# A change to a kernel

A Trainium2 kernel in raw Bass. Each change is traced through the code before it is run; then its result is given, and at the end why.

## The inputs

From the reference program:

~~~python
kernel_name = 'mk_adj_preln_d4_adj_256_09f4ef'
~~~

The reference program's inputs, by name, type and shape:

~~~text
x: float32 [2708, 256]
adj: float32 [2708, 2708]
L0_gnn_Wm: float32 [256, 256]
L0_gnn_al: float32 [64]
L0_gnn_ar: float32 [64]
L1_gnn_gat_W: float32 [3, 256, 256]
L1_gnn_gat_a: float32 [3, 512, 1]
L1_gnn_edge_Wih: float32 [768, 256]
L1_gnn_edge_Whh: float32 [768, 256]
L1_gnn_edge_bih: float32 [768]
L1_gnn_edge_bhh: float32 [768]
L1_gnn_node_Wih: float32 [768, 256]
L1_gnn_node_Whh: float32 [768, 256]
L1_gnn_node_bih: float32 [768]
L1_gnn_node_bhh: float32 [768]
L2_gnn_W: float32 [256, 512]
L3_gnn_W: float32 [256, 256]
L3_gnn_B: float32 [256]
~~~

## The kernel

This version passes the check below. Parts that the changes do not touch are left out, as marked.

~~~python
from contextlib import ExitStack
import numpy as np
import concourse.bass as bass
from concourse import mybir
F32 = mybir.dt.float32
F16 = mybir.dt.float16
BF16 = mybir.dt.bfloat16
FP8 = mybir.dt.float8e4
ALU = mybir.AluOpType
ACT = mybir.ActivationFunctionType
AX = mybir.AxisListType
RMAX = bass.bass_isa.ReduceOp.max
P = 128
def gnn_stack_kernel(nc, t_in, out):
    N, D = t_in["x"].shape[0], 256
    NREAL = out.shape[0]
    NT = N // P
    DC = D // P
    H0, F0 = 4, 64
    C0 = F0 + 1
    H1 = 3
    EPS = 1e-5
    TINY = 1e-30
    NEAR_ZERO = 1e-12
    SLOPE = 0.2
    G0 = [(0, 8), (8, 7), (15, 7)]
# ... lines 27 to 31 left out
    ROUND = 1.5 * 2.0 ** 23
    NORM1 = [(0, 15), (15, NT)]
    NORM2 = [(0, 11), (11, 18), (18, NT)]
    NORM_LAG = 3
    HW_EARLY = 17
    NRING = 5
    NMASK = 29
    MASKED = -240.0
    QUARTER = NT * P // 2
    assert N == NT * P and DC == 2
    with ExitStack() as ctx:
        def sb(name, shape, dt=F32):
            return ctx.enter_context(nc.sbuf_tensor(name, shape, dt))
        sems = {}
        def sem(name):
            if name not in sems:
                sems[name] = ctx.enter_context(nc.semaphore(name))
            return sems[name]
        AT = sb("AT", [P, NT, N], FP8)
        X = sb("X", [P, NT, D])
# ... lines 52 to 55 left out
        junk = scratch[:].bitcast(BF16)
# ... lines 57 to 59 left out
        sens_count = sb("sens_count", [P, len(G0) * NT])
        sens_any = sb("sens_any", [P, 1], mybir.dt.int32)
        AR = 30298
        arena = sb("arena", [P, AR])
        PS = ctx.enter_context(nc.psum_tensor("PS", [P, 8, 512], F32))
        class Arena:
            def __init__(self):
                self.at = 0
# ... lines 68 to 85 left out
        MOV = a0.take(NT, H0, 2, 2 * C0, dt=F16, size=2)
        mask_at = a0.at
        MASK = a0.take(NMASK, 1024, dt=FP8, size=1)
        a0m = Arena()
        a0m.at = mask_at
        HTF = a0m.take(NT, H0 * C0)
        assert a0m.at <= a0.at
        ELB = a0.take(2, 1024)
        STG = a0.take(4, 1024)
        e_at = a0.at
        E = a0.take(8, 4 * C0)
        DA = a0.take(8, 4 * C0)
        a0w = Arena()
        a0w.at = e_at
        WM = a0w.take(DC, D)
        WMT = a0w.take(DC, D)
        TS = a0w.take(3, 4 * 2 * C0)
        HS = a0w.take(2, D)
        HTS = a0w.take(2, D)
        assert a0w.at <= a0.at
        ALR = a0.take(DC, 2 * H0)
        WAL = a0.take(DC, 2 * H0)
        ELR = a0.take(NT, 2 * H0)
        ELC = a0.take(NT * H0)
        NER = a0.take(NT, H0)
        COEF = a0.take(4, NT * H0)
        MX = a0.take(NT * H0)
        ELT = a0.take(P)
        RD = a0.take(8, H0)
        a1 = Arena()
        H32 = a1.take(NT, D)
        HHL = a1.take(NT, 2, D + 2, dt=F16, size=2)
        EB = a1.take(H1, N)
        ab = Arena()
        ab.at = a1.at - H1 * N
        GWT = ab.take(H1 * DC, D)
        AROW = a1.take(2, QUARTER)
        HT1 = AROW[:, 0, 0:4 * P].rearrange("p (s c) -> p s c", s=2)
        WIH = a1.take(DC, 3 * D)
        WHH = a1.take(DC, 3 * D)
        GW = a1.take(H1 * DC, D)
        gru_at = a1.at
        SH = a1.take(4 * P)
        NSS = a1.take(D)
        au = Arena()
        au.at = a1.at - D
        UP = au.take(NT, 3 * H1 + 1, dt=F16, size=2)
        HWS = a1.take(H1, 2, D + 2, dt=F16, size=2)
        TRZ = a1.take(2 * D)
        GT = a1.take(D)
        GN = a1.take(D)
        GD = TRZ[:, 0:D]
        BIAS = a1.take(4 * D, dt=BF16, size=2)
        tmp = Arena()
        tmp.at = gru_at + 4 * P + D
        BR = tmp.take(4 * D)
        BRB = tmp.take(2 * D)
        assert tmp.at <= a1.at - 2 * D
        BP = scratch[:, 0:2 * D].bitcast(BF16)
        a2 = Arena()
        HW = a2.take(2, NT, 2 * (D + 2), dt=F16, size=2)
        MB = a2.take(2, N)
        a2t_at = a2.at
        T = a2.take(NRING, 1024, dt=BF16, size=2)
        PW = a2.take(NRING, 1024, dt=BF16, size=2)
# ... lines 151 to 159 left out
        ES = a2.take(NT, D)
# ... lines 161 to 176 left out
        NEI = a3.take(D)
# ... lines 178 to 181 left out
        MSG = a4.take(NT, D)
# ... lines 183 to 186 left out
        DIST = a4.take(4, 1024)
        RCP = a4.take(2, 1024)
        WT = a4.take(3, 1024)
        DN = sb("DN", [P, NT])
        NOTI = sb("NOTI", [P, P])
        E1 = sb("E1", [P, NT, H1])
        E2 = sb("E2", [P, NT * H1])
        FR = ln[:, 0:H1, :].rearrange("p a b -> p (a b)")
# ... lines 195 to 197 left out
        ET = sb("ET", [P, P])
        ones3 = sb("ones3", [4, P], BF16)
        EP_D = nc.dram_tensor("e_rows", [NT, H1, P], F32, kind="Internal").ap()
        MN_D = nc.dram_tensor("m_rows", [NT, H1, P], F32, kind="Internal").ap()
        H_D = nc.dram_tensor("h_saved", [P, NT, D], F32, kind="Internal").ap()
        HW_D = nc.dram_tensor("hw_saved", [H1, P, NT, 2 * (D + 2)], F16, kind="Internal").ap()
        EL_D = nc.dram_tensor("el_rows", [NT, H0, P], F32, kind="Internal").ap()
        block = ctx.enter_context(nc.Block())
        adjT = t_in["adjT"].rearrange("(j p) i -> j p i", p=P)
        units0 = [(g, h) for g in range(len(G0)) for h in range(H0)]
        chunk0 = [(g, j) for g in range(len(G0)) for j in range(NT)]
        banks_before = {}
        cnt = 0
        for g, (b0, nb) in enumerate(G0):
# ... lines 212 to 216 left out
        def parts_before(q):
            return sum(len(norm_parts[i]) for i in range(q))
        def norm2_blocks(t):
            blocks = []
            for t0, t1 in NORM2[:-1]:
                per_step = 3 if t1 < NT - 6 else 4
                first = t0 + per_step * (t - t1 - NORM_LAG)
                blocks += list(range(max(first, t0), min(first + per_step, t1))) if t >= t1 + NORM_LAG else []
            return blocks
        def row_items(t):
            done = [min(2 * NT, max(0, 2 * NT * s // (NT - 1))) for s in (t - 1, t)]
            return [divmod(i, 2) for i in range(*done)]
        units1 = [(h, g) for h in range(H1) for g in range(len(G0))]
        def layer3_needed(eng):
            eng.wait_ge(sem("flag"), 1)
            return eng.value_load(sens_any[0:1, 0:1], min_val=0, max_val=1)
        def link_on(eng, name):
            s = sem(name)
            state = [0]
            def link(ins):
                state[0] += 1
                ins.then_inc(s, 1)
                eng.wait_ge(s, state[0])
            return link
        @block.sync
        def _(sp):
# ... lines 243 to 246 left out
            def load_chunk(n):
                g, j = chunk0[n]
                b0, nb = G0[g]
                if n >= 4:
                    sp.wait_ge(sem("stg_used"), n - 3)
                    sp.wait_ge(sem("checked"), n - 3)
                sp.dma_start(STG[:, n % 4, 0:nb * P], adjT[j, :, b0 * P:(b0 + nb) * P]
                             ).then_inc(sem(f"stg{n % 4}"), 16)
            def load_el(n):
                g, h = units0[n]
                b0, nb = G0[g]
                if n >= 2:
                    sp.wait_ge(sem("masks_built"), (n - 1) * NT)
                sp.dma_start(ELB[:, n % 2, 0:nb * P].rearrange("p (k q) -> p k q", q=P),
                             EL_D[b0:b0 + nb, h, :].partition_broadcast(P)).then_inc(sem(f"elb{n % 2}"), 16)
# ... lines 262 to 265 left out
            sp.wait_ge(sem("el_rows"), 16)
            load_el(0)
            load_el(1)
            for q in range(4):
                for n in range(NT + 11 * q, NT + 11 * (q + 1)):
                    load_chunk(n)
                load_el(2 + q)
            for n in range(6, len(units0)):
                load_el(n)
            sp.dma_start(A1[:], t_in["gat_a"]).then_inc(sem("w1"), 16)
            sp.dma_start(DN[:], t_in["diag"]).then_inc(sem("dn"), 16)
            sp.wait_ge(sem("bank_full"), banks_before[(len(G0) - 1, H0)] + G0[-1][1])
            sp.dma_start(GWT.rearrange("p (h c) d -> p h c d", h=H1),
                         t_in["gatWT"].rearrange("h (c p) k -> p h c k", p=P)).then_inc(sem("w1"), 16)
            def load_bias(raw, rawb, ih, hh, name):
                sp.dma_start(raw[0:3, 0:3 * D], t_in[ih].partition_broadcast(3)).then_inc(sem(name), 16)
                sp.dma_start(raw[0:3, 3 * D:4 * D], t_in[hh][2 * D:3 * D].partition_broadcast(3)).then_inc(sem(name), 16)
                sp.dma_start(rawb[0:3, :], t_in[hh][0:2 * D].partition_broadcast(3)).then_inc(sem(name), 16)
# ... lines 284 to 298 left out
            def save_products(t):
                sp.wait_ge(sem("hw_lo"), H1 * (t + 1))
                sp.dma_start(HW_D[:, :, t, :].rearrange("h p c -> p h c"),
                             HWS.rearrange("p h a c -> p h (a c)")).then_inc(sem("hw_dma"), 16)
            def load_rows(t, c):
                if t >= 1:
                    sp.wait_ge(sem("rmax"), H1 * (2 * t + c - 1))
                sp.dma_start(AROW[:, c, :], t_in["adj"][t * P:(t + 1) * P, c * QUARTER:(c + 1) * QUARTER]
                             ).then_inc(sem(f"arow{c}"), 16)
            def load_products(h, t0, t1):
                sp.dma_start(HW[:, h % 2, t0:t1, :], HW_D[h, :, t0:t1, :]).then_inc(sem(f"hwb{h % 2}"), 16)
            def load_maxima(h):
                sp.dma_start(MB[:, h % 2, :].rearrange("p (t q) -> p t q", q=P),
                             MN_D[:, h, :].partition_broadcast(P)).then_inc(sem(f"mb{h % 2}"), 16)
# ... lines 313 to 332 left out
            sp.wait_ge(sem("bank_full1"), NT)
            load_products(2, 0, NT)
            load_maxima(2)
            sp.wait_ge(sem("bank_full1"), 2 * NT)
# ... lines 337 to 341 left out
            def write_out(done, before):
                for g, (b0, nb) in enumerate(G0):
                    sp.wait_ge(sem(done), before + b0 + nb)
                    last = b0 + nb == NT
                    full = nb - 1 if last else nb
                    sp.dma_start(out[b0 * P:(b0 + full) * P, :].rearrange("(t p) d -> p t d", p=P),
                                 X[:, b0:b0 + full, :]).then_inc(sem("out"), 16)
                    if last:
                        sp.dma_start(out[(NT - 1) * P:NREAL, :], X[0:NREAL - (NT - 1) * P, NT - 1, :]
                                     ).then_inc(sem("out"), 16)
                sp.wait_ge(sem("out"), 16 * (len(G0) + 1))
            with sp.If(layer3_needed(sp) == 1):
# ... lines 354 to 356 left out
                for m, (g, j) in enumerate(chunk0):
# ... lines 358 to 360 left out
                    sp.dma_start(DIST[:, m % 4, 0:nb * P], adjT[j, :, b0 * P:(b0 + nb) * P]
                                 ).then_inc(sem(f"stg{m % 4}"), 16)
                write_out("x_l3", 0)
            with sp.Else():
                write_out("x_l2", 0)
        @block.gpsimd
        def _(pool):
# ... lines 368 to 379 left out
            for t in range(NT):
                if t >= 3:
                    pool.wait_ge(sem("mov"), t - 2)
                pool.wait_ge(sem("htf"), t + 1)
                pool.tensor_tensor(TS[:, t % 3, :].rearrange("p (h b c) -> p h b c", h=H0, b=2)[:, :, 1, :],
                                   HTF[:, t, :].rearrange("p (h c) -> p h c", c=C0),
                                   COEF[:, 3, t * H0:(t + 1) * H0].unsqueeze(2).to_broadcast([P, H0, C0]),
                                   ALU.mult).then_inc(sem("t_d"), 1)
            for n, (g, h) in enumerate(units0):
                b0, nb = G0[g]
                if n == H0 + 2:
                    pool.wait_ge(sem("sens_max"), 1)
                    pool.partition_all_reduce(small[:, 21:22], small[:, 20:21], P, RMAX).then_inc(sem("sens_gmax"), 1)
                Ev = E[:, 0:nb, :]
                Dv = DA[:, 0:nb, h * C0:(h + 1) * C0]
                co = [COEF[:, q, :].rearrange("p (t h) -> p t h", h=H0)[:, b0:b0 + nb, h:h + 1].to_broadcast([P, nb, C0])
                      for q in range(2)]
# ... lines 397 to 406 left out
                if h == heads - 1:
# ... lines 408 to 413 left out
                    pool.sem_inc(sem("da_used"), 1)
            pool.wait_ge(sem("bank_full"), banks_before[(len(G0) - 1, H0)] + G0[-1][1])
            pool.memset(HHL[:, :, 0, D:D + 2], 1.0).then_inc(sem("hhl_pad"), 1)
            for t in range(NT):
# ... lines 418 to 421 left out
            def gru_tail(count, t, h_blk, trz, n, d):
                pool.wait_ge(sem("n"), count)
                link(pool.tensor_tensor(d, h_blk, n, ALU.subtract))
                link(pool.tensor_scalar(trz[:, D:2 * D], trz[:, D:2 * D], 0.5, 0.5, ALU.mult, ALU.add))
                link(pool.tensor_tensor(d, trz[:, D:2 * D], d, ALU.mult))
                link(pool.tensor_tensor(d, d, n, ALU.add))
                link(pool.tensor_scalar(d, d, DN[:, t:t + 1], 1.0, ALU.mult, ALU.mult))
                pool.tensor_tensor(X[:, t, :], X[:, t, :], d, ALU.add).then_inc(sem("gru_x"), 1)
# ... lines 430 to 439 left out
            pool.wait_ge(sem("bank_full1"), H1 * NT)
# ... lines 441 to 455 left out
        def _(act):
# ... lines 457 to 463 left out
            def norm_sqrt(q, part=0):
                t0, t1 = norm_parts[q][part]
                count = parts_before(q) + part + 1
                act.wait_ge(sem("var"), count)
                act.activation(ln[:, 1, t0:t1], ln[:, 0, t0:t1], ACT.Sqrt).then_inc(sem("sqrt"), 1)
            def norm_ready(q, part=0):
                act.wait_ge(sem("rstd"), parts_before(q) + part + 1)
            def norm_block(q, t, full, high=None):
                act.activation(full[:, t, :], X[:, t, :], ACT.Relu, bias=ln[:, 5, t:t + 1],
                               scale=ln[:, 2, t:t + 1]).then_inc(sem(f"h{q}"), 1)
                if high is not None:
                    act.activation(high[:, t, 0, 0:D], X[:, t, :], ACT.Relu, bias=ln[:, 5, t:t + 1],
                                   scale=ln[:, 2, t:t + 1]).then_inc(sem(f"hi{q}"), 1)
            norm_sqrt(0)
            norm_ready(0)
            def norm(t):
                if t >= 2:
                    act.wait_ge(sem("h_tr"), t - 1)
                act.activation(HS[:, t % 2, :], X[:, t, :], ACT.Relu, bias=ln[:, 5, t:t + 1],
                               scale=ln[:, 2, t:t + 1]).then_inc(sem("h"), 1)
            def ht_out(t):
                act.wait_ge(sem("ht_mm"), t + 1)
                act.activation(HTF[:, t, :].rearrange("p (h c) -> p h c", c=C0)[:, :, 0:F0],
                               PS[:, 2 + t % 2, 0:D].rearrange("p (h c) -> p h c", c=F0), ACT.Copy
                               ).then_inc(sem("htf"), 1)
            norm(0)
            for t in range(NT):
# ... lines 491 to 493 left out
                if t >= 2:
                    act.wait_ge(sem("ht_mm"), t - 1)
                act.activation(HTS[:, t % 2, :], PS[:, t % 2, 0:D], ACT.Copy).then_inc(sem("hT"), 1)
                if t >= 1:
                    ht_out(t - 1)
# ... lines 499 to 505 left out
                act.activation(MOV[:, t, :, 0, :], TS[:, t % 3, :].rearrange("p (h c) -> p h c", h=H0), ACT.Copy
                               ).then_inc(sem("mov_hi"), 1)
            pos = 0
            casts = list(range(NT, 3 * NT))
            for g, (b0, nb) in enumerate(G0):
                for u in range(H0 + 1):
                    if g == 0 and u < 4:
                        for n in casts[11 * u:11 * (u + 1)]:
                            gg, j = chunk0[n]
                            bb, nn = G0[gg]
                            act.wait_ge(sem(f"stg{n % 4}"), 16 * (n // 4 + 1))
                            act.activation(AT[:, j, bb * P:(bb + nn) * P], STG[:, n % 4, 0:nn * P], ACT.Copy, saturate=False
                                           ).then_inc(sem("stg_used"), 1)
                    if u == 0:
                        if g >= 1:
                            act.wait_ge(sem("da_used"), g)
# ... lines 522 to 525 left out
                    if g == 0 and u == 0:
                        act.wait_ge(sem("mov"), NT)
                    for k in range(nb):
                        act.wait_ge(sem("bank_full"), banks_before[(g, u)] + k + 1)
                        act.activation((DA if u == 0 else E)[:, k, :], PS[:, k, 0:4 * C0], ACT.Copy
                                       ).then_inc(sem("bank_free"), 1)
            def turn_mask(g, j):
                blk = AT[:, j, G0[g][0] * P:(G0[g][0] + G0[g][1]) * P]
                act.activation(blk, blk, ACT.Copy, scale=-MASKED, bias=MASKED, saturate=False).then_inc(sem("ab"), 1)
            norm_ready(1, 0)
            for t in range(NT + 1):
# ... lines 537 to 589 left out
                            act.wait_ge(sem("p_used"), m - NRING + 1)
                        act.activation(PW[:, m % NRING, 0:nb * P], T[:, m % NRING, 0:nb * P], ACT.Exp, scale=LN2
                                       ).then_inc(sem("p_exp"), 1)
# ... lines 593 to 649 left out
        def _(dve):
            link = link_on(dve, "dve_chain")
            def norm_stats(q, t):
                dve.bn_stats(stats[:, t, :], X[:, t, :]).then_inc(sem("st"), 1)
                dve.wait_ge(sem("st"), q * NT + t + 1)
                dve.bn_aggr(mv[:, t, :], stats[:, t, :]).then_inc(sem("ag"), 1)
            def norm_scales(q, part=0):
# ... lines 657 to 668 left out
                dve.scalar_tensor_tensor(out=row[5], in0=mv[:, t0:t1, 0], scalar=-1.0, in1=row[2],
                                         op0=ALU.mult, op1=ALU.mult).then_inc(sem("rstd"), 1)
            for t in range(NT):
                if t == 0:
                    dve.wait_ge(sem("x_in"), 32)
                norm_stats(0, t)
            norm_scales(0)
            def count_sensitive(n):
                nb = G0[chunk0[n][0]][1]
                if n >= 1:
                    dve.wait_ge(sem("checked"), n)
                dve.scalar_tensor_tensor(out=junk[:, 0:nb * P], in0=STG[:, n % 4, 0:nb * P], scalar=1.0,
                                         in1=STG[:, n % 4, 0:nb * P], op0=ALU.is_lt, op1=ALU.logical_and,
                                         accum_out=sens_count[:, n:n + 1]).then_inc(sem("checked"), 1)
            dve.wait_ge(sem("rstd"), 1)
            for t in range(8):
                nb = G0[0][1]
                dve.wait_ge(sem(f"stg{t % 4}"), 16 * (t // 4 + 1))
                dve.tensor_copy(AT[:, t, 0:nb * P], STG[:, t % 4, 0:nb * P], saturate=False).then_inc(sem("stg_used"), 1)
                count_sensitive(t)
            dve.wait_ge(sem("wal_mm"), 1)
            dve.tensor_copy(WAL, PS[:, 4, 0:2 * DC * H0].rearrange("p (c n) -> p c n", c=DC)).then_inc(sem("wal"), 1)
            for t in range(8, NT):
                nb = G0[0][1]
                dve.wait_ge(sem(f"stg{t % 4}"), 16 * (t // 4 + 1))
                dve.tensor_copy(AT[:, t, 0:nb * P], STG[:, t % 4, 0:nb * P], saturate=False).then_inc(sem("stg_used"), 1)
                count_sensitive(t)
            dve.wait_ge(sem("ht_mm"), NT)
# ... lines 697 to 703 left out
            CO = [COEF[:, q, :].rearrange("p (t h) -> p t h", h=H0) for q in range(4)]
# ... lines 705 to 714 left out
            def low_part(t):
                dve.wait_ge(sem("mov_hi"), t + 1)
                dve.tensor_tensor(MOV[:, t, :, 1, :], TS[:, t % 3, :].rearrange("p (h c) -> p h c", h=H0),
                                  MOV[:, t, :, 0, :], ALU.subtract).then_inc(sem("mov"), 1)
            for t in range(NT):
                if t >= 3:
                    dve.wait_ge(sem("mov"), t - 2)
                dve.wait_ge(sem("htf"), t + 1)
                dve.tensor_tensor(TS[:, t % 3, :].rearrange("p (h b c) -> p h b c", h=H0, b=2)[:, :, 0, :],
# ... lines 724 to 728 left out
            low_part(NT - 1)
            dve.wait_ge(sem("mov"), NT)
            dve.wait_ge(sem("t_d"), NT)
            def reciprocals(g, heads):
                dve.wait_ge(sem("e_used"), g * H0 + heads)
                RDg = RD[:, 0:G0[g][1], 0:heads]
                link(dve.tensor_scalar(RDg, DA[:, 0:G0[g][1], :].rearrange("p k (h c) -> p k h c", c=C0)
                                       [:, :, 0:heads, F0], TINY, None, ALU.max))
                dve.reciprocal(RDg, RDg).then_inc(sem("rden0"), 1)
            for n, (g, h) in enumerate(units0):
                b0, nb = G0[g]
                dve.wait_ge(sem(f"elb{n % 2}"), 16 * (n // 2 + 1))
                for j in range(NT):
                    m = n * NT + j
                    if g >= 1 and h == 0:
                        dve.wait_ge(sem("stg_used"), g * NT + j + 1)
                    if g == 0 and h == 0 and j == 0:
                        dve.wait_ge(sem("stg_used"), NT)
                    if m >= NMASK:
                        n_old, j_old = divmod(m - NMASK, NT)
                        g_old, h_old = units0[n_old]
                        if j_old < NT - 1:
                            dve.wait_ge(sem("mask_used"), n_old * (NT - 1) + j_old + 1)
                        else:
                            dve.wait_ge(sem("bank_full"), banks_before[(g_old, h_old + 1)] + G0[g_old][1])
                    dve.scalar_tensor_tensor(out=MASK[:, m % NMASK, 0:nb * P], in0=ELB[:, n % 2, 0:nb * P],
                                             scalar=NER[:, j, h:h + 1], in1=AT[:, j, b0 * P:(b0 + nb) * P],
                                             op0=ALU.is_gt, op1=ALU.mult, saturate=False).then_inc(sem("masks_built"), 1)
                    if n == len(units0) - 1 and 3 <= j < 3 + NORM1[0][1]:
                        if j == 3:
                            dve.wait_ge(sem("da_used"), len(G0) - 1)
                        norm_stats(1, j - 3)
                    if g == 0 and j % 2 == 1:
                        nn = NT + h * NT // 2 + j // 2
                        dve.wait_ge(sem(f"stg{nn % 4}"), 16 * (nn // 4 + 1))
                        count_sensitive(nn)
                if n == H0:
                    dve.wait_ge(sem("checked"), len(chunk0))
                    dve.tensor_reduce(small[:, 20:21], sens_count[:], AX.X, ALU.max).then_inc(sem("sens_max"), 1)
                if n == H0 + 3:
                    dve.wait_ge(sem("sens_gmax"), 1)
                    dve.tensor_scalar(sens_any[:], small[:, 21:22], 0.0, None, ALU.is_gt).then_inc(sem("flag"), 1)
                if h == 0 and g >= 1:
                    reciprocals(g - 1, H0)
            norm_scales(1, 0)
            reciprocals(len(G0) - 1, H0 - 1)
            dve.wait_ge(sem("bank_full"), banks_before[(len(G0) - 1, 1)])
            for t in range(NT):
                blk = AT[:, t, t * P:(t + 1) * P]
                dve.tensor_tensor(blk, blk, NOTI[:], ALU.mult, saturate=False).then_inc(sem("diag0"), 1)
            g, h = units0[-1]
            b0, nb = G0[g]
# ... lines 781 to 793 left out
            link(dve.tensor_tensor(Xh, Xh, Dv[:, :, 0:F0], ALU.add))
            dve.wait_ge(sem("da_used"), len(G0))
            dve.sem_inc(sem("x_l0"), 1)
            dve.wait_ge(sem("u_mm"), 1)
# ... lines 798 to 806 left out
            def bias_sum(br, brb, loaded, count):
                dve.wait_ge(sem(loaded), count)
                link(dve.tensor_tensor(br[0:3, 0:2 * D], br[0:3, 0:2 * D], brb[0:3, :], ALU.add))
            def bias_part(k, br, bp, bias):
                link(dve.tensor_copy(bp[0:3, :], br[0:3, :]))
                if k < 2:
                    link(dve.tensor_tensor(br[0:3, :], br[0:3, :], bp[0:3, :], ALU.subtract))
                if k == 0:
                    ins = dve.tensor_scalar(bias[0:3, :], bp[0:3, :], ident[0:3, 0:1], None, ALU.mult)
                else:
                    ins = dve.scalar_tensor_tensor(out=bias[0:3, :], in0=bp[0:3, :], scalar=ident[0:3, k:k + 1],
                                                   in1=bias[0:3, :], op0=ALU.mult, op1=ALU.add)
                link(ins)
# ... lines 820 to 853 left out
            def row_max(t, c):
                dve.wait_ge(sem(f"arow{c}"), 16 * (t + 1))
                if t // (NT // 2) == c:
                    dve.wait_ge(sem("row_diag"), t + 1)
                for h in range(H1):
                    if t + c + h > 0:
                        dve.wait_ge(sem("rmax"), H1 * (2 * t + c) + h)
                    dve.tensor_tensor_reduce(junk, AROW[:, c, :],
                                             EB[:, h, c * QUARTER:(c + 1) * QUARTER], 1.0, 0.0, ALU.mult, ALU.max,
                                             M2[:, t, c, h:h + 1]).then_inc(sem("rmax"), 1)
            def gru_new(count, t, trz, gt):
                dve.wait_ge(sem("trz"), count)
                dve.wait_ge(sem("nb_mm"), count)
                if count >= 2:
                    dve.wait_ge(sem("n"), count - 1)
                nb_bank = PS[:, 3 + t % 2, :]
                link(dve.scalar_tensor_tensor(out=gt, in0=trz[:, 0:D], scalar=1.0, in1=nb_bank[:, D:2 * D],
                                              op0=ALU.add, op1=ALU.mult))
                dve.scalar_tensor_tensor(out=gt, in0=gt, scalar=0.5, in1=nb_bank[:, 0:D],
                                         op0=ALU.mult, op1=ALU.add).then_inc(sem("u"), 1)
# ... lines 874 to 892 left out
            def denominators(h, t0, t1, loads):
                dve.wait_ge(sem(f"hwb{h % 2}"), 16 * loads)
                w = HW[:, h % 2, t0:t1, :]
                f = FRv[:, t0:t1, h:h + 1]
                link(dve.tensor_copy(w[:, :, D:D + 1], f))
                dve.tensor_tensor(w[:, :, 2 * D + 2:2 * D + 3], f, w[:, :, D:D + 1], ALU.subtract
                                  ).then_inc(sem("hw_f"), 1)
            def attention_out(n):
                h, g = units1[n]
                b0, nb = G0[g]
                for k0 in range(0, nb, 4):
                    k1 = min(k0 + 4, nb)
                    dve.wait_ge(sem("bank_full1"), h * NT + b0 + k1)
                    link(dve.tensor_scalar(ln[:, 3, k0:k1], PS[:, k0:k1, D], TINY, float(H1), ALU.max, ALU.mult))
                    link(dve.reciprocal(ln[:, 4, k0:k1], ln[:, 3, k0:k1]))
                    for k in range(k0, k1):
                        if h == 0:
                            ins = dve.tensor_scalar(ES[:, b0 + k, :], PS[:, k, 0:D], ln[:, 4, k:k + 1], None, ALU.mult)
                        else:
                            ins = dve.scalar_tensor_tensor(out=ES[:, b0 + k, :], in0=PS[:, k, 0:D],
                                                           scalar=ln[:, 4, k:k + 1], in1=ES[:, b0 + k, :],
                                                           op0=ALU.mult, op1=ALU.add)
                        ins.then_inc(sem("es_done"), 1)
            m = 0
            for n, (h, g) in enumerate(units1):
# ... lines 918 to 923 left out
                for j in range(NT):
                    if m >= NRING:
                        dve.wait_ge(sem("p_exp"), m - NRING + 1)
                    dve.scalar_tensor_tensor(out=T[:, m % NRING, 0:nb * P], in0=MB[:, h % 2, b0 * P:(b0 + nb) * P],
                                             scalar=E1[:, j, h:h + 1], in1=AT[:, j, b0 * P:(b0 + nb) * P],
                                             op0=ALU.add, op1=ALU.min).then_inc(sem("t_built"), 1)
                    if n == 0 and j == 3:
                        denominators(0, HW_EARLY, NT, 2)
# ... lines 932 to 934 left out
                        bias_sum(BR2, BRB2, "bn", 48)
                    if n == 7 and j in (7, 11, 15):
                        bias_part((j - 7) // 4, BR2, BP2, BIAS2)
                    if j == 2 and n >= 1:
                        attention_out(n - 1)
                    m += 1
            attention_out(len(units1) - 1)
            dve.sem_inc(sem("bias_n"), 1)
            dve.wait_ge(sem("p_used"), H1 * len(G0) * NT)
            def low_half(t):
                dve.wait_ge(sem("h2"), t + 1)
                dve.wait_ge(sem("hi2"), t + 1)
                dve.tensor_tensor(HHL2[:, t, 1, 0:D], H2[:, t, :], HHL2[:, t, 0, 0:D], ALU.subtract
                                  ).then_inc(sem("lo2"), 1)
            for t in range(NT + 1):
                if t < NT:
                    link(dve.tensor_scalar(AT[:, t, :], AT[:, t, :], 0.0, None, ALU.is_equal, saturate=False))
                    blk = AT[:, t, t * P:(t + 1) * P]
                    dve.scalar_tensor_tensor(out=blk, in0=ident[:], scalar=DN[:, t:t + 1], in1=blk, op0=ALU.mult,
                                             op1=ALU.add, saturate=False).then_inc(sem("at_back"), 1)
                if t >= 1:
                    gru_new(NT + t, t - 1, TRZ2, GT2)
# ... lines 957 to 990 left out
                def weights(m, nb):
                    dve.wait_ge(sem("sens"), m + 1)
                    if m >= 3:
                        dve.wait_ge(sem("w_used"), m - 2)
                    dve.scalar_tensor_tensor(out=WT[:, m % 3, 0:nb * P], in0=DIST[:, m % 4, 0:nb * P], scalar=1.0,
                                             in1=RCP[:, m % 2, 0:nb * P], op0=ALU.is_lt, op1=ALU.mult
                                             ).then_inc(sem("w_built"), 1)
# ... lines 998 to 1017 left out
        def _(pe):
# ... lines 1019 to 1025 left out
            def transposes(t):
                pe.wait_ge(sem("h"), t + 1)
                if t >= 2:
                    pe.wait_ge(sem("hT"), t - 1)
                for c in range(DC):
                    ins = pe.transpose(PS[:, t % 2, c * P:(c + 1) * P], HS[:, t % 2, c * P:(c + 1) * P], ident[:])
                ins.then_inc(sem("h_tr"), 1)
# ... lines 1033 to 1048 left out
            pe.wait_ge(sem("elc"), 1)
            pe.transpose(PS[0:NT * H0, 6, 0:P], ELC, ident[:]).then_inc(sem("elT_mm"), 1)
            pe.wait_ge(sem("el_t"), 1)
            pe.wait_ge(sem("mov"), NT)
            for g, (b0, nb) in enumerate(G0):
                for j in range(NT):
                    pe.wait_ge(sem("stg_used"), g * NT + j + 1)
                    for k in range(nb):
                        if j == 0 and g >= 1:
                            pe.wait_ge(sem("bank_free"), min(banks_before[(g, 0)], banks_before[(g, 0)] - G0[g - 1][1] + k + 1))
                        for q in range(2):
                            ins = pe.matmul(PS[:, k, 0:4 * C0], AT[:, j, (b0 + k) * P:(b0 + k + 1) * P],
                                            MOV[:, j, :, q, C0:2 * C0], start=(j == 0 and q == 0),
                                            stop=(j == NT - 1 and q == 1))
                        if j == NT - 1:
                            ins.then_inc(sem("bank_full"), 1)
                for h in range(H0):
                    n = g * H0 + h
                    for j in range(NT):
                        m = n * NT + j
                        pe.wait_ge(sem("masks_built"), m + 1)
                        for k in range(nb):
                            if j == 0:
                                pe.wait_ge(sem("bank_free"), banks_before[(g, h)] + k + 1)
                            ins = pe.matmul(PS[:, k, 0:4 * C0], MASK[:, m % NMASK, k * P:(k + 1) * P],
                                            MOV[:, j, h, :, :].rearrange("p q c -> p (q c)"), start=(j == 0), stop=(j == NT - 1))
                            if j == NT - 1:
                                ins.then_inc(sem("bank_full"), 1)
                        if j < NT - 1:
                            ins.then_inc(sem("mask_used"), 1)
            pe.wait_ge(sem("w1"), 32)
            pe.wait_ge(sem("bank_free"), banks_before[(len(G0) - 1, H0)] + G0[-1][1])
            for kc in range(DC):
                for h in range(H1):
# ... lines 1083 to 1086 left out
            def h1_transposes(t):
                pe.wait_ge(sem("h1"), t + 1)
                if t >= 2:
                    pe.wait_ge(sem("h1T"), t - 1)
                for c in range(DC):
                    ins = pe.transpose(PS[:, t % 2, c * P:(c + 1) * P], H32[:, t, c * P:(c + 1) * P], ident[:])
                ins.then_inc(sem("h1_tr"), 1)
# ... lines 1094 to 1163 left out
            pe.wait_ge(sem("mt"), 1)
            pe.wait_ge(sem("hw_lo"), H1 * NT)
            pe.wait_ge(sem("u"), NT)
            m = 0
            for h in range(H1):
                pe.wait_ge(sem("hw_f"), [1, 3, 4][h])
                for g, (b0, nb) in enumerate(G0):
                    for j in range(NT):
                        pe.wait_ge(sem("p_exp"), m + 1)
                        if m == HW_EARLY:
                            pe.wait_ge(sem("hw_f"), 2)
                        for k in range(nb):
                            if j == 0 and (h, g) != (0, 0):
                                nb_old = G0[g - 1][1]
                                pe.wait_ge(sem("es_done"), h * NT + b0 - nb_old + min(k + 1, nb_old))
                            weights, w = PW[:, m % NRING, k * P:(k + 1) * P], HW[:, h % 2, j, :]
                            pe.matmul(PS[:, k, 0:D + 1], weights, w[:, 0:D + 1], start=(j == 0), stop=False)
                            ins = pe.matmul(PS[:, k, 0:D + 1], weights, w[:, D + 2:2 * D + 3], start=False,
                                            stop=(j == NT - 1))
                            if j == NT - 1:
                                ins.then_inc(sem("bank_full1"), 1)
                            elif k == nb - 1:
                                ins.then_inc(sem("p_used"), 1)
                        if j == NT - 1:
                            pe.wait_ge(sem("bank_full1"), h * NT + b0 + nb)
                            pe.sem_inc(sem("p_used"), 1)
                        m += 1
            pe.wait_ge(sem("wn"), 32)
            pe.wait_ge(sem("h_back"), 16)
            def node_transposes(t):
                if t >= 2:
                    pe.wait_ge(sem("sh"), NT + t - 1)
                bank = 0 if t % 2 == 0 else 5
                for c in range(DC):
                    pe.transpose(PS[:, bank, c * P:(c + 1) * P], ES[:, t, c * P:(c + 1) * P], ident[:])
                for c in range(DC):
                    ins = pe.transpose(PS[:, bank, (DC + c) * P:(DC + c + 1) * P], H32B[:, t, c * P:(c + 1) * P], ident[:])
                ins.then_inc(sem("tb"), 1)
# ... lines 1202 to 1242 left out
                def h3_transposes(t):
                    pe.wait_ge(sem("h3"), t + 1)
                    if t >= 2:
                        pe.wait_ge(sem("h3T"), t - 1)
                    for c in range(DC):
                        ins = pe.transpose(PS[:, t % 2, c * P:(c + 1) * P], H3[:, t, c * P:(c + 1) * P], ident[:])
                    ins.then_inc(sem("h3_tr"), 1)
# ... lines 1250 to 1281 left out
def kernel(**inputs):
# ... lines 1283 to 1288 left out
    def padded_to(a, rows, cols):
        out = _np.zeros((rows, cols), a.dtype)
        out[:a.shape[0], :a.shape[1]] = a
        return out
# ... lines 1293 to 1319 left out
    t_in = {k: nc.dram_tensor(f"in_{k}", v.shape, _mybir.dt.from_np(v.dtype), kind="ExternalInput").ap()
            for k, v in arrays.items()}
    out = nc.dram_tensor("out", (n, a["x"].shape[1]), _mybir.dt.float32, kind="ExternalOutput").ap()
# ... lines 1323 to 1326 left out
~~~

## The check

Each version is built for the chip and then run in the instruction-level simulator with its race detector on. The run must end, and the outputs must be finite and agree with the reference within bounds. A version can fail by a data race, a semaphore race, a deadlock, NaN or inf, wrong values, a read of memory that it has not written, or a refusal by the build. The simulator fills memory that was never written with NaN and refuses most reads of bytes that still belong to an earlier tile. The race detector takes semaphore waits and drains, with what follows from them, as order. Queue order serves between TensorE's matmuls and transposes, except in the row-tile case below; on another engine it does not order a compute instruction's write after an earlier compute instruction's read, whatever the distance. It also counts as data races, when nothing orders them, two engines on one PSUM bank and 32-partition quadrant, reads included; two matmuls from different row tiles of one tiling mode into one bank and quadrant; and two Pool instructions in which different Q7 cores both read or both write the same 16 partitions, the cores being counted from each operand's start partition. A wait on an engine's compute instruction covers its earlier compute instructions. Most reads of SBUF or PSUM bytes last written under another tensor's name are refused, padding included.

## Change 1, to the kernel above

~~~diff
--- before.py
+++ after.py
@@ -223,6 +223,15 @@
                 first = t0 + per_step * (t - t1 - NORM_LAG)
                 blocks += list(range(max(first, t0), min(first + per_step, t1))) if t >= t1 + NORM_LAG else []
             return blocks
+        casts_before = {}
+        n = NT
+        for g, counts in enumerate([(8, 4, 5, 3, 2), (8, 4, 4, 3, 3)]):
+            for u, c in enumerate(counts):
+                casts_before[(g, u)] = list(range(n, n + c))
+                n += c
+        assert n == len(chunk0)
+        def rounds(size):
+            return ([list(range(size))] + [[j] for j in range(size, NT - size)] + [list(range(NT - size, NT))])
         def row_items(t):
             done = [min(2 * NT, max(0, 2 * NT * s // (NT - 1))) for s in (t - 1, t)]
             return [divmod(i, 2) for i in range(*done)]
@@ -247,9 +256,11 @@
             def load_chunk(n):
                 g, j = chunk0[n]
                 b0, nb = G0[g]
-                if n >= 4:
+                if 4 <= n < NT + 4:
                     sp.wait_ge(sem("stg_used"), n - 3)
                     sp.wait_ge(sem("checked"), n - 3)
+                if n >= NT + 4:
+                    sp.wait_ge(sem("summed"), n - 3 - NT)
                 sp.dma_start(STG[:, n % 4, 0:nb * P], adjT[j, :, b0 * P:(b0 + nb) * P]
                              ).then_inc(sem(f"stg{n % 4}"), 16)
             def load_el(n):
@@ -266,12 +277,14 @@
             sp.wait_ge(sem("el_rows"), 16)
             load_el(0)
             load_el(1)
-            for q in range(4):
-                for n in range(NT + 11 * q, NT + 11 * (q + 1)):
-                    load_chunk(n)
-                load_el(2 + q)
-            for n in range(6, len(units0)):
-                load_el(n)
+            for g in range(len(G0) - 1):
+                for u in range(H0 + 1):
+                    for n in casts_before[(g, u)]:
+                        load_chunk(n)
+                    if u < H0:
+                        load_el(2 + g * H0 + u)
+            load_el(len(units0) - 2)
+            load_el(len(units0) - 1)
             sp.dma_start(A1[:], t_in["gat_a"]).then_inc(sem("w1"), 16)
             sp.dma_start(DN[:], t_in["diag"]).then_inc(sem("dn"), 16)
             sp.wait_ge(sem("bank_full"), banks_before[(len(G0) - 1, H0)] + G0[-1][1])
@@ -387,9 +400,13 @@
                                    ALU.mult).then_inc(sem("t_d"), 1)
             for n, (g, h) in enumerate(units0):
                 b0, nb = G0[g]
-                if n == H0 + 2:
+                if n == 2 * H0 + 2:
                     pool.wait_ge(sem("sens_max"), 1)
                     pool.partition_all_reduce(small[:, 21:22], small[:, 20:21], P, RMAX).then_inc(sem("sens_gmax"), 1)
+                for c in (casts_before.get((g, 0), []) if h == 0 else []) + casts_before.get((g, h + 1), []):
+                    v = STG[:, c % 4, 0:G0[chunk0[c][0]][1] * P]
+                    pool.wait_ge(sem("below"), c - NT + 1)
+                    pool.tensor_tensor(v, v, junk[:, 0:v.shape[1]], ALU.mult).then_inc(sem("product"), 1)
                 Ev = E[:, 0:nb, :]
                 Dv = DA[:, 0:nb, h * C0:(h + 1) * C0]
                 co = [COEF[:, q, :].rearrange("p (t h) -> p t h", h=H0)[:, b0:b0 + nb, h:h + 1].to_broadcast([P, nb, C0])
@@ -506,16 +523,28 @@
                 act.activation(MOV[:, t, :, 0, :], TS[:, t % 3, :].rearrange("p (h c) -> p h c", h=H0), ACT.Copy
                                ).then_inc(sem("mov_hi"), 1)
             pos = 0
-            casts = list(range(NT, 3 * NT))
+            def magnitudes(n):
+                v = STG[:, n % 4, 0:G0[chunk0[n][0]][1] * P]
+                act.wait_ge(sem("product"), n - NT + 1)
+                act.activation(v, v, ACT.Abs, accum_out=sens_count[:, n:n + 1]).then_inc(sem("summed"), 1)
             for g, (b0, nb) in enumerate(G0):
                 for u in range(H0 + 1):
-                    if g == 0 and u < 4:
-                        for n in casts[11 * u:11 * (u + 1)]:
-                            gg, j = chunk0[n]
-                            bb, nn = G0[gg]
-                            act.wait_ge(sem(f"stg{n % 4}"), 16 * (n // 4 + 1))
-                            act.activation(AT[:, j, bb * P:(bb + nn) * P], STG[:, n % 4, 0:nn * P], ACT.Copy, saturate=False
-                                           ).then_inc(sem("stg_used"), 1)
+                    for n in casts_before.get((g, u), []):
+                        gg, j = chunk0[n]
+                        bb, nn = G0[gg]
+                        act.wait_ge(sem(f"stg{n % 4}"), 16 * (n // 4 + 1))
+                        act.activation(AT[:, j, bb * P:(bb + nn) * P], STG[:, n % 4, 0:nn * P], ACT.Copy, saturate=False
+                                       ).then_inc(sem("stg_used"), 1)
+                        if n == NT:
+                            act.wait_ge(sem("checked"), NT)
+                        else:
+                            act.wait_ge(sem("product"), n - NT)
+                        act.activation(junk[:, 0:nn * P], STG[:, n % 4, 0:nn * P], ACT.Relu, scale=-1.0, bias=1.0
+                                       ).then_inc(sem("below"), 1)
+                        if n > NT:
+                            magnitudes(n - 1)
+                        if n == len(chunk0) - 1:
+                            magnitudes(n)
                     if u == 0:
                         if g >= 1:
                             act.wait_ge(sem("da_used"), g)
@@ -680,15 +709,9 @@
                 dve.scalar_tensor_tensor(out=junk[:, 0:nb * P], in0=STG[:, n % 4, 0:nb * P], scalar=1.0,
                                          in1=STG[:, n % 4, 0:nb * P], op0=ALU.is_lt, op1=ALU.logical_and,
                                          accum_out=sens_count[:, n:n + 1]).then_inc(sem("checked"), 1)
-            dve.wait_ge(sem("rstd"), 1)
-            for t in range(8):
-                nb = G0[0][1]
-                dve.wait_ge(sem(f"stg{t % 4}"), 16 * (t // 4 + 1))
-                dve.tensor_copy(AT[:, t, 0:nb * P], STG[:, t % 4, 0:nb * P], saturate=False).then_inc(sem("stg_used"), 1)
-                count_sensitive(t)
             dve.wait_ge(sem("wal_mm"), 1)
             dve.tensor_copy(WAL, PS[:, 4, 0:2 * DC * H0].rearrange("p (c n) -> p c n", c=DC)).then_inc(sem("wal"), 1)
-            for t in range(8, NT):
+            for t in range(NT):
                 nb = G0[0][1]
                 dve.wait_ge(sem(f"stg{t % 4}"), 16 * (t // 4 + 1))
                 dve.tensor_copy(AT[:, t, 0:nb * P], STG[:, t % 4, 0:nb * P], saturate=False).then_inc(sem("stg_used"), 1)
@@ -758,14 +781,11 @@
                         if j == 3:
                             dve.wait_ge(sem("da_used"), len(G0) - 1)
                         norm_stats(1, j - 3)
-                    if g == 0 and j % 2 == 1:
-                        nn = NT + h * NT // 2 + j // 2
-                        dve.wait_ge(sem(f"stg{nn % 4}"), 16 * (nn // 4 + 1))
-                        count_sensitive(nn)
-                if n == H0:
-                    dve.wait_ge(sem("checked"), len(chunk0))
+                if n == 2 * H0 + 1:
+                    dve.wait_ge(sem("checked"), NT)
+                    dve.wait_ge(sem("summed"), len(chunk0) - NT)
                     dve.tensor_reduce(small[:, 20:21], sens_count[:], AX.X, ALU.max).then_inc(sem("sens_max"), 1)
-                if n == H0 + 3:
+                if n == len(units0) - 1:
                     dve.wait_ge(sem("sens_gmax"), 1)
                     dve.tensor_scalar(sens_any[:], small[:, 21:22], 0.0, None, ALU.is_gt).then_inc(sem("flag"), 1)
                 if h == 0 and g >= 1:
@@ -900,8 +920,8 @@
             def attention_out(n):
                 h, g = units1[n]
                 b0, nb = G0[g]
-                for k0 in range(0, nb, 4):
-                    k1 = min(k0 + 4, nb)
+                for k0 in range(0, nb, 2):
+                    k1 = min(k0 + 2, nb)
                     dve.wait_ge(sem("bank_full1"), h * NT + b0 + k1)
                     link(dve.tensor_scalar(ln[:, 3, k0:k1], PS[:, k0:k1, D], TINY, float(H1), ALU.max, ALU.mult))
                     link(dve.reciprocal(ln[:, 4, k0:k1], ln[:, 3, k0:k1]))
@@ -935,7 +955,7 @@
                         bias_sum(BR2, BRB2, "bn", 48)
                     if n == 7 and j in (7, 11, 15):
                         bias_part((j - 7) // 4, BR2, BP2, BIAS2)
-                    if j == 2 and n >= 1:
+                    if j == 4 and n >= 1:
                         attention_out(n - 1)
                     m += 1
             attention_out(len(units1) - 1)
@@ -1049,33 +1069,35 @@
             pe.wait_ge(sem("elc"), 1)
             pe.transpose(PS[0:NT * H0, 6, 0:P], ELC, ident[:]).then_inc(sem("elT_mm"), 1)
             pe.wait_ge(sem("el_t"), 1)
-            pe.wait_ge(sem("mov"), NT)
             for g, (b0, nb) in enumerate(G0):
-                for j in range(NT):
-                    pe.wait_ge(sem("stg_used"), g * NT + j + 1)
+                for js in rounds(2):
+                    pe.wait_ge(sem("stg_used"), g * NT + js[-1] + 1)
+                    if g == 0:
+                        pe.wait_ge(sem("mov"), js[-1] + 1)
                     for k in range(nb):
-                        if j == 0 and g >= 1:
+                        if js[0] == 0 and g >= 1:
                             pe.wait_ge(sem("bank_free"), min(banks_before[(g, 0)], banks_before[(g, 0)] - G0[g - 1][1] + k + 1))
-                        for q in range(2):
-                            ins = pe.matmul(PS[:, k, 0:4 * C0], AT[:, j, (b0 + k) * P:(b0 + k + 1) * P],
-                                            MOV[:, j, :, q, C0:2 * C0], start=(j == 0 and q == 0),
-                                            stop=(j == NT - 1 and q == 1))
-                        if j == NT - 1:
+                        for j in js:
+                            for q in range(2):
+                                ins = pe.matmul(PS[:, k, 0:4 * C0], AT[:, j, (b0 + k) * P:(b0 + k + 1) * P],
+                                                MOV[:, j, :, q, C0:2 * C0], start=(j == 0 and q == 0),
+                                                stop=(j == NT - 1 and q == 1))
+                        if js[-1] == NT - 1:
                             ins.then_inc(sem("bank_full"), 1)
                 for h in range(H0):
-                    n = g * H0 + h
-                    for j in range(NT):
-                        m = n * NT + j
-                        pe.wait_ge(sem("masks_built"), m + 1)
+                    m = (g * H0 + h) * NT
+                    for js in rounds(4):
+                        pe.wait_ge(sem("masks_built"), m + js[-1] + 1)
                         for k in range(nb):
-                            if j == 0:
+                            if js[0] == 0:
                                 pe.wait_ge(sem("bank_free"), banks_before[(g, h)] + k + 1)
-                            ins = pe.matmul(PS[:, k, 0:4 * C0], MASK[:, m % NMASK, k * P:(k + 1) * P],
-                                            MOV[:, j, h, :, :].rearrange("p q c -> p (q c)"), start=(j == 0), stop=(j == NT - 1))
-                            if j == NT - 1:
-                                ins.then_inc(sem("bank_full"), 1)
-                        if j < NT - 1:
-                            ins.then_inc(sem("mask_used"), 1)
+                            for j in js:
+                                ins = pe.matmul(PS[:, k, 0:4 * C0], MASK[:, (m + j) % NMASK, k * P:(k + 1) * P],
+                                                MOV[:, j, h, :, :].rearrange("p q c -> p (q c)"), start=(j == 0), stop=(j == NT - 1))
+                                if j == NT - 1:
+                                    ins.then_inc(sem("bank_full"), 1)
+                                elif k == nb - 1:
+                                    ins.then_inc(sem("mask_used"), 1)
             pe.wait_ge(sem("w1"), 32)
             pe.wait_ge(sem("bank_free"), banks_before[(len(G0) - 1, H0)] + G0[-1][1])
             for kc in range(DC):
@@ -1164,30 +1186,30 @@
             pe.wait_ge(sem("mt"), 1)
             pe.wait_ge(sem("hw_lo"), H1 * NT)
             pe.wait_ge(sem("u"), NT)
-            m = 0
             for h in range(H1):
                 pe.wait_ge(sem("hw_f"), [1, 3, 4][h])
                 for g, (b0, nb) in enumerate(G0):
-                    for j in range(NT):
-                        pe.wait_ge(sem("p_exp"), m + 1)
-                        if m == HW_EARLY:
+                    m = (h * len(G0) + g) * NT
+                    for js in rounds(2):
+                        pe.wait_ge(sem("p_exp"), m + js[-1] + 1)
+                        if m + js[-1] == HW_EARLY:
                             pe.wait_ge(sem("hw_f"), 2)
                         for k in range(nb):
-                            if j == 0 and (h, g) != (0, 0):
+                            if js[0] == 0 and (h, g) != (0, 0):
                                 nb_old = G0[g - 1][1]
                                 pe.wait_ge(sem("es_done"), h * NT + b0 - nb_old + min(k + 1, nb_old))
-                            weights, w = PW[:, m % NRING, k * P:(k + 1) * P], HW[:, h % 2, j, :]
-                            pe.matmul(PS[:, k, 0:D + 1], weights, w[:, 0:D + 1], start=(j == 0), stop=False)
-                            ins = pe.matmul(PS[:, k, 0:D + 1], weights, w[:, D + 2:2 * D + 3], start=False,
-                                            stop=(j == NT - 1))
-                            if j == NT - 1:
-                                ins.then_inc(sem("bank_full1"), 1)
-                            elif k == nb - 1:
-                                ins.then_inc(sem("p_used"), 1)
-                        if j == NT - 1:
+                            for j in js:
+                                weights, w = PW[:, (m + j) % NRING, k * P:(k + 1) * P], HW[:, h % 2, j, :]
+                                pe.matmul(PS[:, k, 0:D + 1], weights, w[:, 0:D + 1], start=(j == 0), stop=False)
+                                ins = pe.matmul(PS[:, k, 0:D + 1], weights, w[:, D + 2:2 * D + 3], start=False,
+                                                stop=(j == NT - 1))
+                                if j == NT - 1:
+                                    ins.then_inc(sem("bank_full1"), 1)
+                                elif k == nb - 1:
+                                    ins.then_inc(sem("p_used"), 1)
+                        if js[-1] == NT - 1:
                             pe.wait_ge(sem("bank_full1"), h * NT + b0 + nb)
                             pe.sem_inc(sem("p_used"), 1)
-                        m += 1
             pe.wait_ge(sem("wn"), 32)
             pe.wait_ge(sem("h_back"), 16)
             def node_transposes(t):
~~~

### Trace

1. The hunks in order.
   - `casts_before`, `rounds`: host tables only.
   - `load_chunk`: the gate on STG reuse becomes `summed` from n = 26.
   - sp loop: order of chunk loads and `load_el`.
   - Pool: all-reduce moves to n = 10; a product over STG slot and `junk`; waits `below`, increments `product`.
   - ACT: casts spread over (g, u), plus Relu into `junk` and Abs with accumulator into `sens_count`; `below`, `summed`.
   - DVE start: the `rstd` wait goes; the WAL copy precedes all 22 casts.
   - DVE mask loop: `count_sensitive` removed; reduce at n = 9, flag at n = 11.
   - `attention_out`: groups of 2, called at j = 4.
   - PE layer 0: `mov` waited per round, `rounds(2)` and `rounds(4)`.
   - PE layer 1: `rounds(2)` over PW with NRING = 5.

2. Tables. G0 sums to NT = 22, so `len(chunk0)` is 66. Counts 8+4+5+3+2 = 22 and 8+4+4+3+3 = 22 carry n from 22 to 66, so the assert holds. `rounds(4)` is [0..3], [4]..[17], [18..21]; `rounds(2)` is [0,1], [2]..[19], [20,21]. Each covers every j once.

3. Does a load overwrite an STG slot in use? Chunk 22 is in slot 2: cast, Relu, Pool product in place, ACT Abs in place. Load 26 waits `summed` ≥ 26-3-22 = 1, the Abs of chunk 22, which waited `product` ≥ 1 and lies behind the cast and Relu. Load 65 waits 40, chunk 61, the slot's last user. Loads 22 to 25 still wait `stg_used` and `checked`, up to 22. The `stg` semaphores never have two loads outstanding on one slot.

4. Is `junk` raced? Relu for n = 22 waits `checked` ≥ 22, so the DVE writes are over. Relu for n > 22 waits `product` ≥ n-22, the product of chunk n-1. Pool reads after `below` ≥ c-22+1. Later DVE writes of `junk` follow `dve.wait_ge(sem("summed"), len(chunk0) - NT)`. A chunk needs at most 7*128 = 896 bf16 elements, below the 1408 that `row_max` already uses.

5. Are the new operands legal, and is the test equivalent? Pool's tensor_tensor takes two SBUF inputs, and STG and `junk` both start at partition 0. ACT Relu and Abs are filler in every table set, by the Trainium skill's ScalarE page. The accumulator output sums along the free dimension. For finite x, |x * relu(1-x)| is positive exactly when x is nonzero and below 1, short of underflow. bf16 keeps the exponent of 1-x, so nothing near 1 vanishes. The maximum is only compared with 0. How the builder materialises `bias=1.0` for Relu is not printed; it is a residual risk.

6. Deadlock among ACT, Pool, sp and DVE in g = 0? Chunks 30 to 33 sit behind `load_el(2)`, which waits `masks_built` 22; these masks fit the 29 slots without PE. Chunks 34 to 38 wait 44 masks; mask 43 reuses mask 14, used by PE in unit 0 after ACT has evacuated u = 0. ACT reaches its u = 2 casts after evacuating u = 1, so PE can advance. Chunks 39 to 41 and 42 to 43 wait 66 and 88, with the same margin. Pool takes (0,0) and (0,1) before E of unit 0; ACT casts both before filling that E. The orders agree.

7. Deadlock at the group change? ACT at chunk 45 waits `product` ≥ 23, chunk 44, which Pool takes only in iteration 4, after finishing g = 0. That finish may need `rden0`, which DVE gives after the masks of unit 4. Those masks need `stg_used` up to 44 (chunks to 43, already cast), elb 4 (loaded after 66 masks), and slots back to mask 109-29 = 80, unit 3 j = 14, reached once ACT evacuated u = 3. `reciprocals(0, 4)` needs `e_used` 4 from Pool. ACT evacuates u = 4 before chunk 44, so E of unit 3 exists. Nothing in this chain waits for chunk 45; the suspected cycle is open.

8. Rest of g = 1. `load_el(6)` waits 110 masks, exactly units 0 to 4, then chunks 52 to 55 load. ACT reaches them after `da_used` ≥ 1 and the DA evacuation. Chunks 63 to 65 wait 176 masks, units 0 to 7, while DVE needs them only at unit 8 (`stg_used` 64 to 66). DVE after unit 9 waits `summed` 44, which ACT reached at (1,4). Pool at n = 10 waits `sens_max`; DVE waits `sens_gmax` only after unit 11's masks. No cycle.

9. Could `stg_used` be met by either DVE or ACT increments? DVE makes all 22 of its increments before it writes any TS, and ACT's casts follow its `mov_hi` copies of TS. The order survives the WAL move. Removing the `rstd` wait takes only a wait on DVE's own last norm instruction; WAL writes neither `ln` nor `mv`. Whether `wal_mm` depends on a later sp load lies partly in lines left out; no printed line shows such a dependence.

10. Does PE start on banks still being read? The full `mov` 22 wait goes, but the first round waits `mov` ≥ 2. That covers DVE's earlier PSUM reads and, through `mov_hi`, ACT's earlier ones. The `el_t` wait covers the bank 6 copy. ACT's part between `ht_out` and the `mov_hi` loop is partly unprinted. MOV rows are read only under `mov` ≥ js[-1]+1. DA and TS overlap, but ACT still waits `mov` NT before writing DA.

11. Mask counts. Each unit gives 21 `mask_used` (j = 18, 19, 20 at k = nb-1 in the last round) and nb `bank_full`, as DVE's formulas expect. The last round needs mask m+21, whose slot held m-8, freed in the previous unit. In the DA pass `start` holds only at j = 0, q = 0 per bank, and `bank_full` follows j = 21, q = 1.

12. PW ring. Round [0,1] needs exp base+1, which needs `p_used` base-3. Round [20,21] needs exp base+21, hence `p_used` through j = 16. Both are available. `p_used` rises at k = nb-1 after every earlier bank's use of that slot, and j = 21 is counted by `sem_inc`. 17 is a single-j round, so the `hw_f` 2 wait still fires.

13. Does moving `attention_out` to j = 4 stall PE? PE waits `es_done` at the next unit's first round. DVE must first build T base+4, which waits `p_exp` ≥ base, the previous unit's last exp. That needs no progress on the new unit. A call at j = 4 is the latest before the ring would need a new exp, and even that would come. In groups of 2, nb = 7 gives 0:2, 2:4, 4:6, 6:7; `bank_full1` covers k1. Rewriting `ln[:, 4, 0:7]` in g = 1 is ordered by PE's wait on `es_done` 7; column 7 is not rewritten there, and g = 2 waits higher counts.

14. Weighing. No race, cycle or miscounted semaphore appears in the printed lines. The riskiest access is Pool's in-place product on the STG slot with shared `junk`, closed by `act.wait_ge(sem("product"), n - NT)` and by `sp.wait_ge(sem("summed"), n - 3 - NT)`. What remains is the unprinted start-up order around `wal_mm` and the Relu bias constant. The forecast is a pass.

Verdict before the run: it passes the check (chance of passing: 82 in 100).

### Result

The version passed the check.

## Why change 1 passed

A near version deadlocked:

~~~text
DeadlockException: Deadlock detected!
simulate(): machine quiescent with 65 timeline(s) still parked — deadlock:
  core 0 I-10270: parked on SemWait { wait: SyncWait { sync_type: semaphore, id: 159, ant_name: Some("bank_free"), wait_mode: sem_ge_imm, wait_value: Some(69), wait_reg: None }, receive_overhead_ns: 29 }
  core 0 I-102
~~~

From that version to this one:

~~~diff
--- before.py
+++ after.py
@@ -282,6 +282,8 @@
                     for n in casts_before[(g, u)]:
                         load_chunk(n)
-                    if 2 + g * (H0 + 1) + u < len(units0):
-                        load_el(2 + g * (H0 + 1) + u)
+                    if u < H0:
+                        load_el(2 + g * H0 + u)
+            load_el(len(units0) - 2)
+            load_el(len(units0) - 1)
             sp.dma_start(A1[:], t_in["gat_a"]).then_inc(sem("w1"), 16)
             sp.dma_start(DN[:], t_in["diag"]).then_inc(sem("dn"), 16)
~~~

The easiest place to break is the sync engine's single program order. `load_el(n)` waits `masks_built` ≥ (n - 1) * 22, and every chunk load printed after it waits too.

By the code, unit 8 is the first of group 2. Its masks need `stg_used` ≥ 44 + j + 1, up to 66, so chunks 63 to 65 must not sit behind a wait for that unit. In this version `if u < H0:` with `load_el(2 + g * H0 + u)` puts no load later than `load_el(9)` before them. That one needs 176 masks, units 0 to 7. Loads 10 and 11 come after all chunks.

The near version used `g * (H0 + 1)`. At g = 1, u = 3 it issued `load_el(10)`, needing 198 masks, before chunks 63 to 65. DVE could build only 195: at j = 19 it waits `stg_used` ≥ 64, the cast of chunk 63.

ACT casts those chunks at (1, 4) before it evacuates that pass's banks. The message's `bank_free` 69 fits: 40 + 4 * 7 = 68 banks are evacuated before (1, 4), and PE's group 2 first pass asks for 75 - 7 + 0 + 1 = 69. The message does not name the other parked instructions, so the full cycle is read from the code.

On a chip. No chip run of this version is shown, and a pass in the simulator leaves that open.

The trace in hindsight. Step 8 decided it: chunks 63 to 65 wait for 176 masks, units 0 to 7, while unit 8 is the first to need them. That is exactly the margin the near version lost. Steps 6 and 7 correctly clear the earlier loads and the group change. The result settles, for the simulator, the doubts left in step 5 about the Relu bias constant and in step 9 about start-up order around `wal_mm`; both rested on builder behaviour or left-out lines, as did part of step 10.

To carry over. When loads of two kinds are interleaved on one in-order queue, compute for each blocking wait the last unit it needs, and check that this unit uses no load placed later on that queue, above all at a group's end.
